# A change to a kernel

A Trainium2 kernel in raw Bass for eight cores. Each change is traced through the code before it is run; then its result is given, and at the end why.

## The inputs

From the reference program:

~~~python
kernel_name = 'mk_xattn_seq_d2_seqx_r8_250fe8'
~~~

The reference program's inputs, by name, type and shape, before any split over the cores:

~~~text
x: float32 [4, 256, 256]
ctx_2048: float32 [4, 256, 256]
mask_Bx1xSxS2_ff0: float32 [4, 1, 256, 256]
L0_xattn_ln1_scale: float32 [256]
L0_xattn_ln1_offset: float32 [256]
L0_xattn_wq1: float32 [256, 2048]
L0_xattn_bq1: float32 [2048]
L0_xattn_wk1: float32 [256, 2048]
L0_xattn_bk1: float32 [2048]
L0_xattn_wv1: float32 [256, 2048]
L0_xattn_bv1: float32 [2048]
L0_xattn_wo1: float32 [2048, 256]
L0_xattn_bo1: float32 [256]
L0_xattn_bias_k1: float32 [1, 1, 16, 128]
L0_xattn_bias_v1: float32 [1, 1, 16, 128]
L0_xattn_ln2_scale: float32 [256]
L0_xattn_ln2_offset: float32 [256]
L0_xattn_wq2: float32 [256, 2048]
L0_xattn_bq2: float32 [2048]
L0_xattn_wk2: float32 [256, 2048]
L0_xattn_bk2: float32 [2048]
L0_xattn_wv2: float32 [256, 2048]
L0_xattn_bv2: float32 [2048]
L0_xattn_wo2: float32 [2048, 256]
L0_xattn_bo2: float32 [256]
L0_xattn_bias_k2: float32 [1, 1, 16, 128]
L0_xattn_bias_v2: float32 [1, 1, 16, 128]
L0_xattn_ln_mlp_scale: float32 [256]
L0_xattn_ln_mlp_offset: float32 [256]
L0_xattn_w_fc1: float32 [256, 1024]
L0_xattn_b_fc1: float32 [1024]
L0_xattn_w_fc2: float32 [1024, 256]
L0_xattn_b_fc2: float32 [256]
L1_xattn_Wq: float32 [256, 256]
L1_xattn_bq: float32 [256]
L1_xattn_Wk: float32 [256, 64]
L1_xattn_bk: float32 [64]
L1_xattn_Wv: float32 [256, 64]
L1_xattn_bv: float32 [64]
L1_xattn_Wo: float32 [256, 256]
L1_xattn_bo: float32 [256]
L1_xattn_gamma: float32 [256]
L1_xattn_beta: float32 [256]
~~~

## The kernel

This version passes the check below. Parts that the changes do not touch are left out, as marked.

~~~python
from contextlib import ExitStack
import concourse.bass as bass
from concourse import mybir
F32 = mybir.dt.float32
F32R = mybir.dt.float32r
ALU = mybir.AluOpType
ACT = mybir.ActivationFunctionType
AX = mybir.AxisListType
NCORES = 8
P = 128
B, S, D = 4, 256, 256
Q = B * S // NCORES
HALVES = S // Q
KC = D // P
TC = S // P
LN_EPS, L1_EPS = 1e-5, 1e-6
H, K = 16, 128
LAYERS = 2
HG = 2
NG = H // HG
GC = HG * K
GROUPS = LAYERS * NG
LAST = GROUPS - 1
T1 = S + 1
TP = S + 2
NKV = 2 * KC * GC
NPKV = NKV + 2 * GC
NQ, NO = KC * GC, HG * D
RAW_KV, SPLIT_KV = 3, 3
RAW_QO, SPLIT_QO = 3, 2
RING = NG
C_LS, C_LO, C_BK, C_LK, C_LV = H, H + KC, H + 2 * KC, 2 * H + 2 * KC, 3 * H + 2 * KC
NSCALED = H + 2 * KC
NCOL = 4 * H + 2 * KC
KVH, GR, HD = 8, 4, 8
NH = KVH * GR
REP = 4
BIG = 3.0e38
NPR = 3
F = 1024
FC = F // P
C_MLP = LAYERS * NCOL
C_B1 = C_MLP + 2 * KC
C_GQ = C_B1 + FC
NCOLS = C_GQ + KVH
R_BO, R_B2, R_L1BO, R_GAMMA, R_BETA, R_BKV = 0, 2 * D, 3 * D, 4 * D, 5 * D, 6 * D
KVW = 2 * KVH * HD
NROWS = R_BKV + KVW
NGW = KC * D + KC * KVW + GR * D
VW = 2 * KVH * HD
def key_value_jobs(G):
    if G == 0:
        return [("V", 1)], [], [], [], []
    if G < NG - 1:
        return [("K", G + 1), ("V", G + 1)], [], [], [], []
    if G == NG - 1:
        return [("K", 8), ("V", 8)], [("K", 9)], [("V", 9), ("K", 10), ("V", 10)], [("K", 11)], [("V", 11)]
    order = [("K", 12), ("V", 12), ("K", 13), ("V", 13), ("K", 14), ("K", 15), ("V", 14), ("V", 15)]
    return [order[G - NG]], [], [], [], []
def early_splits(G):
    if G < NG:
        return [G + 3]
    return {8: [13], 10: [14], 11: [15]}.get(G, [])
LATE_SPLITS = [11, 12]
def build(nc, x_d, ctx_d, wkv_d, wq_d, wo_d, cols_d, rows_d, mask_d, ident_d, w1_d, w2_d, gw_d, gmask_d, out_d):
    with ExitStack() as es:
        def sb(name, shape, dt=F32):
            return es.enter_context(nc.sbuf_tensor(name, shape, dt))
        def sbs(name, n, shape, dt=F32):
            return [sb(f"{name}{i}", shape, dt) for i in range(n)]
        def bank(name, shape):
            return es.enter_context(nc.psum_tensor(name, shape, F32))
        def sem(name):
            return es.enter_context(nc.semaphore(name))
        def sems(name, n):
            return [sem(f"{name}{i}") for i in range(n)]
        x, xb = sb("x", [P, D]), sb("xb", [P, D])
        ident, cols, rows = sb("ident", [P, P]), sb("cols", [P, NCOLS]), sb("rows", [P, NROWS])
# ... lines 79 to 88 left out
        gw = sb("gw", [P, NGW])
        keys_hi, keys_lo = sb("keys_hi", [P, RING * HG, TP], F32R), sb("keys_lo", [P, RING * HG, TP], F32R)
        lk = sb("lk", [P, LAYERS * H])
        values = sb("values", [P, RING, TC, GC])
        hT = sb("hT", [P, KC, Q])
        Qh, Ql = sbs("Qh", 2, [P, HG, Q], F32R), sbs("Ql", 2, [P, HG, Q], F32R)
        prob = sb("prob", [P, HG, T1])
        PT = sbs("PT", 2, [P, HG, TC, Q])
# ... lines 97 to 102 left out
        kvn, kn_hi = sb("kvn", [P, TC, KVW]), sb("kn_hi", [P, TC, KVH * HD], F32R)
        kn_lo = sb("kn_lo", [P, TC, KVH * HD])
        Kr = sb("Kr", [P, KVH, S])
        KP = sbs("KP", 4, [P, GR, S], F32R) + [
            w[:, :].rearrange("p (g t) -> p g t", g=GR) for i in (1, 2) for w in (wkvh[i], wkvl[i])]
        Kx = sb("Kx", [P, TC, KVH, REP * GR * HD])
        W4 = sb("W4", [P, KC, KVH, REP, GR * HD])
        QT = sb("QT", [P, KVH, Q], F32R)
        gnmax = sb("gnmax", [P, KVH, GR])
        gsum, grsum, table_use = sb("gsum", [P, KVH, GR]), sb("grsum", [P, KVH, GR]), sb("table_use", [P, 1])
        NPT = TC * GR * Q
        key_space = [k[:, :, :].rearrange("p h t -> p (h t)") for k in (keys_hi, keys_lo)]
        gPTh, gPTl = ([space[:, i * NPT:(i + 1) * NPT] for i in range(2)] for space in key_space)
        Vp = [space[:, 2 * NPT:2 * NPT + KVH * (VW + HD)] for space in key_space]
        scale_rows = prob[:, :, :].rearrange("p h t -> p (h t)")[:, 0:GR * VW].rearrange(
            "p (g r k d) -> p g r k d", g=GR, r=2, k=KVH)
        out_scale, Og = (pt[:, :, :, :].rearrange("p h t q -> p (h t q)") for pt in PT)
        w1 = wkv_ring[:, 0:KC * F].rearrange("p (k f) -> p k f", k=KC)
        w2 = wkv_ring[:, KC * F:KC * F + FC * D].rearrange("p (f d) -> p f d", f=FC)
        gprob = [wqo_ring[:, i * GR * S:(i + 1) * GR * S].rearrange("p (g t) -> p g t", g=GR) for i in range(NPR)]
# ... lines 123 to 125 left out
        Qb, Ob = bank("Qb", [P, 512]), bank("Ob", [P, 512])
        Sb = [bank(f"Sb{i}", [P, 512]) for i in range(2)]
        PTb, Wb = bank("PTb", [P, HG, TC, Q]), bank("Wb", [P, 512])
# ... lines 129 to 145 left out
        q_done, q_hi, q_lo, scored, max_done = (sem(n) for n in ("q_done", "q_hi", "q_lo", "scored", "max_done"))
# ... lines 147 to 151 left out
        gkv_done, kvn_ready, kn_hi_done, kn_lo_done = (
            sem(n) for n in ("gkv_done", "kvn_ready", "kn_hi_done", "kn_lo_done"))
        kx_ready, kx_turned, kr_out, kp_ready = (sem(n) for n in ("kx_ready", "kx_turned", "kr_out", "kp_ready"))
        vp_zeroed, vp_hi, vp_ready = sem("vp_zeroed"), sem("vp_hi"), sem("vp_ready")
        bq_scaled, w4_ready, xT_done, xT_out = sem("bq_scaled"), sem("w4_ready"), sem("xT_done"), sem("xT_out")
        table_used = sem("table_used")
        gq_done, gq_hi, gq_lo = sem("gq_done"), sem("gq_hi"), sem("gq_lo")
        g_scored, g_masked, g_exp, g_turned = sem("g_scored"), sem("g_masked"), sem("g_exp"), sem("g_turned")
        gpt_hi, gpt_lo, g_pv, g_rsum = sem("gpt_hi"), sem("gpt_lo"), sem("g_pv"), sem("g_rsum")
        scale_spread, scale_turned, scale_out = sem("scale_spread"), sem("scale_turned"), sem("scale_out")
        og_ready, last_done = sem("og_ready"), sem("last_done")
        centered, shifted, stored = sem("centered"), sem("shifted"), sem("stored")
        block = es.enter_context(nc.Block())
        def col(layer, c, n=1):
            return cols[:, layer * NCOL + c:layer * NCOL + c + n]
        def landed(J):
            return wkv_in[J % RAW_KV], (J // RAW_KV + (1 if J % RAW_KV else 0)) * 16
        def wk_at(w, kc, h):
            return w[:, kc * GC + h * K:kc * GC + (h + 1) * K]
        def wv_at(w, kc):
            return w[:, KC * GC + kc * GC:KC * GC + (kc + 1) * GC]
        def over_columns(col_ap, n, width):
            return col_ap.rearrange("p (n o) -> p n o", o=1).to_broadcast([P, n, width])
        gq_w = gw[:, 0:KC * D].rearrange("p (k c) -> p k c", k=KC)
        gkv_w = gw[:, KC * D:KC * (D + KVW)].rearrange("p (k c) -> p k c", k=KC)
        go_w = gw[:, KC * (D + KVW):].rearrange("p (g c) -> p g c", g=GR)
        def own_places(t, part):
            return Vp[t].rearrange("p (h c) -> p h c", c=VW + HD)[:, :, part * KVH * HD:part * KVH * HD + HD]
        def query_place(k):
            return [(Wb, 0, 1), (PTb_flat, 0, 2), (Qb, 0, 3), (Qb, 1, 3)][k] if k < 4 else (Ob, k - 4, 4)
        def grouped_scores(k, half):
            if k % 2 == 0:
                return Sb[half]
            return (Kb, Vb)[half][:, :, :].rearrange("p a b -> p (a b)")
        def grouped_turned(t):
            return (PTb[:, :, :, :].rearrange("p a b q -> p (a b) q"), Wb[:, :].rearrange("p (a q) -> p a q", q=Q))[t]
        @block.sync
        def _(sp):
            def load_wkv(J):
                if J == RAW_KV:
                    sp.wait_ge(k_done, 1)
                    sp.wait_ge(v_done, 1)
                elif J > RAW_KV:
                    sp.wait_ge(wkv_lo, J - RAW_KV)
                if J >= RAW_KV:
                    sp.wait_ge(vrow_ready, J - RAW_KV + 1)
                sp.dma_start(wkv[J % RAW_KV], wkv_d[J]).then_inc(wkv_in[J % RAW_KV], 16)
            def load_wq(G):
                if G >= RAW_QO:
                    sp.wait_ge(q_done, G - RAW_QO + 1)
                sp.dma_start(wq[G % RAW_QO], wq_d[G]).then_inc(wq_in[G % RAW_QO], 16)
            def load_wo(G):
                if G >= RAW_QO:
                    sp.wait_ge(wo_lo, G - RAW_QO + 1)
                sp.dma_start(wo[G % RAW_QO], wo_d[G]).then_inc(wo_in[G % RAW_QO], 16)
            half = KC * GC
            sp.dma_start(cT[:, :, :], ctx_d).then_inc(ctx_in, 16)
            sp.dma_start(wkv[0][:, 0:half], wkv_d[0][:, 0:half]).then_inc(wk0_in, 16)
            sp.dma_start(ident[:, :], ident_d).then_inc(ident_in, 16)
            sp.dma_start(cols[:, :], cols_d).then_inc(cols_in, 16)
            sp.dma_start(wkv[0][:, half:NKV], wkv_d[0][:, half:NKV]).then_inc(wv0_in, 16)
            load_wq(0)
            load_wkv(1)
            sp.dma_start(wkv[0][:, NKV:NPKV], wkv_d[0][:, NKV:NPKV]).then_inc(row0_in, 16)
            load_wq(1)
            load_wo(0)
            load_wkv(2)
            load_wkv(3)
            load_wq(2)
            load_wo(1)
            load_wo(2)
            sp.dma_start(gmask[:, :], gmask_d).then_inc(gmask_in, 16)
            sp.dma_start(rows[:, :], rows_d).then_inc(rows_in, 16)
            for J in range(RAW_KV + 1, 12):
                load_wkv(J)
                load_wq(J - 1)
                if J >= RAW_QO + 2:
                    load_wo(J - 2)
            sp.dma_start(gw[:, :], gw_d).then_inc(gw_in, 16)
            load_wkv(12)
            load_wo(10)
            load_wq(11)
            for J in range(13, GROUPS):
                load_wkv(J)
            sp.dma_start(mask[:, :], mask_d).then_inc(mask_in, 16)
            for J in range(12, GROUPS):
                load_wo(J - 1)
                load_wq(J)
            load_wo(LAST)
            sp.wait_ge(wkv_lo, LAST)
            sp.wait_ge(vrow_ready, GROUPS)
            sp.dma_start(w1, w1_d).then_inc(w1_in, 16)
            sp.dma_start(w2, w2_d).then_inc(w2_in, 16)
            sp.wait_ge(shifted, 1)
            sp.dma_start(out_d, y).then_inc(stored, 16)
            sp.wait_ge(stored, 16)
        @block.gpsimd
        def _(pool):
            pool.dma_start(x[:, :], x_d).then_inc(x_in, 16)
            pool.memset(minus_half[:, :], -0.5).then_inc(rstd_step, 1)
            def value_row(J):
                raw = wkv[J % RAW_KV]
                if J:
                    pool.wait_ge(*landed(J))
                if J >= SPLIT_KV:
                    pool.wait_ge(v_out, J - SPLIT_KV + 1)
                pool.tensor_tensor(vrow[J % SPLIT_KV][:, :], raw[:, NKV:NKV + GC], raw[:, NKV + GC:NPKV],
                                   ALU.subtract).then_inc(vrow_ready, 1)
            def split_wkv(J):
                i = J % SPLIT_KV
                pool.wait_ge(wkv_hi, J)
                pool.wait_ge(wkv_lo, J - 1)
                pool.tensor_tensor(wkvl[i][:, :], wkv[J % RAW_KV][:, 0:NKV], wkvh[i][:, :].bitcast(F32),
                                   ALU.subtract).then_inc(wkv_lo, 1)
                value_row(J)
            def learned_keys(layer):
                if layer:
                    pool.wait_ge(scored, NG)
                col2 = over_columns(lk[:, layer * H:(layer + 1) * H], H, 2)
                pool.tensor_copy(keys_hi[:, :, S:TP], col2).then_inc(lk_hi, 1)
                pool.wait_ge(lk_hi, layer + 1)
                pool.tensor_tensor(keys_lo[:, :, S:TP], col2, keys_hi[:, :, S:TP].bitcast(F32),
                                   ALU.subtract).then_inc(lk_ready, 1)
            def deviation(n, eps):
                pool.wait_ge(var_ready, n + 1)
                pool.tensor_scalar(rstd[:, :], mv[:, 1:2], eps, None, ALU.add).then_inc(rstd_step, 1)
                pool.wait_ge(rstd_step, n + 2)
                pool.tensor_tensor(rstd[:, :], rstd[:, :], minus_half[:, :], ALU.pow).then_inc(rstd_ready, 1)
            def residual(n, row):
                pool.wait_ge(rows_in, 16)
                pool.wait_ge(x_in, 16)
                if n:
                    pool.wait_ge(x_new, n)
                pool.tensor_tensor(xb[:, :], x[:, :], rows[:, row:row + D], ALU.add).then_inc(xb_ready, 1)
            def grouped_keys():
                pool.wait_ge(kvn_ready, 1)
                pool.tensor_copy(kn_hi[:, :, :], kvn[:, :, 0:KVH * HD]).then_inc(kn_hi_done, 1)
                pool.wait_ge(kn_hi_done, 1)
                pool.tensor_tensor(kn_lo[:, :, :], kvn[:, :, 0:KVH * HD], kn_hi[:, :, :].bitcast(F32),
                                   ALU.subtract).then_inc(kn_lo_done, 1)
                pool.wait_ge(kn_lo_done, 1)
                for t in range(TC):
# ... lines 294 to 296 left out
                        out = Kx[:, t, :, r * GR * HD:(r + 1) * GR * HD].rearrange("p h (g d) -> p h g d", d=HD)
                        pool.tensor_copy(out, src).then_inc(kx_ready, 1)
            def grouped_values():
                pool.wait_ge(scored, GROUPS)
                for t in range(TC):
                    pool.memset(Vp[t].bitcast(F32), 0.0).then_inc(vp_zeroed, 1)
                pool.wait_ge(vp_zeroed, TC)
                values_of = [kvn[:, t, KVH * HD:KVW].rearrange("p (h d) -> p h d", d=HD) for t in range(TC)]
                for t in range(TC):
                    pool.tensor_copy(own_places(t, 0), values_of[t]).then_inc(vp_hi, 1)
                pool.wait_ge(vp_hi, TC)
                for t in range(TC):
                    pool.tensor_tensor(own_places(t, 1), values_of[t], own_places(t, 0).bitcast(F32),
                                       ALU.subtract).then_inc(vp_ready, 1)
            def key_blocks(k):
                pool.wait_ge(kr_out, k // 2 + 1)
                if k >= 4:
                    pool.wait_ge(k_done, 15)
                    pool.wait_ge(v_done, 15)
                rows_k = Kr[:, k, :].rearrange("p (o t) -> p o t", o=1).to_broadcast([P, GR, S])
                head = gmask[:, :].rearrange("p (g o) -> p g o", o=1).to_broadcast([P, GR, S])
                pool.tensor_tensor(KP[k][:, :, :], rows_k, head, ALU.mult).then_inc(kp_ready, 1)
            deviation(0, LN_EPS)
            pool.wait_ge(cols_in, 16)
            for layer in range(LAYERS):
                pool.tensor_tensor(lk[:, layer * H:(layer + 1) * H], col(layer, C_LK, H), col(layer, C_BK, H),
                                   ALU.subtract).then_inc(lk_step, 1)
            pool.wait_ge(lk_step, LAYERS)
            learned_keys(0)
# ... lines 326 to 346 left out
            for kc in range(KC):
                pool.tensor_copy(W4[:, kc, :, :, :], gq_w[:, kc, :].rearrange("p (k o c) -> p k o c", k=KVH, o=1)
                                 .to_broadcast([P, KVH, REP, GR * HD])).then_inc(w4_ready, 1)
            grouped_values()
            deviation(2, LN_EPS)
# ... lines 352 to 354 left out
            residual(3, R_L1BO)
            for k in range(4, KVH):
                key_blocks(k)
            pool.wait_ge(g_rsum, 1)
            for part in range(2):
                pool.tensor_copy(scale_rows[:, :, part, :, :], grsum[:, :, :].rearrange("p k (g o) -> p g k o", o=1)
                                 .to_broadcast([P, GR, KVH, HD])).then_inc(scale_spread, 1)
            deviation(3, L1_EPS)
        @block.scalar
        def _(act):
            def key_hi(J):
                act.wait_ge(k_done, J + 1)
                if J >= RING:
                    act.wait_ge(scored, J - RING + 1)
                i = J % RING * HG
                act.activation(keys_hi[:, i:i + HG, 0:S], Kb[:, :, :], ACT.Copy).then_inc(k_hi, 1)
            def weights_hi(J):
                act.wait_ge(*landed(J))
                if J > SPLIT_KV:
                    act.wait_ge(k_done, J - SPLIT_KV + 1)
                    act.wait_ge(v_done, J - SPLIT_KV + 1)
                act.activation(wkvh[J % SPLIT_KV][:, :], wkv[J % RAW_KV][:, 0:NKV], ACT.Copy).then_inc(wkv_hi, 1)
            def output_weights_hi(G):
                act.wait_ge(wo_in[G % RAW_QO], (G // RAW_QO + 1) * 16)
                if G >= SPLIT_QO:
                    act.wait_ge(wo_done, G - SPLIT_QO + 1)
                act.activation(woh[G % SPLIT_QO][:, :], wo[G % RAW_QO],
                               ACT.Copy).then_inc(wo_hi, 1)
            def query_hi(G):
                layer, g = divmod(G, NG)
                act.wait_ge(q_done, G + 1)
                if G >= 2:
                    act.wait_ge(scored, G - 1)
                for h in range(HG):
                    ins = act.activation(Qh[G % 2][:, h, :], Qb[:, h * Q:(h + 1) * Q], ACT.Identity,
                                         bias=col(layer, g * HG + h))
                ins.then_inc(q_hi, 1)
            def output_hi(G):
                layer, g = divmod(G, NG)
                act.wait_ge(pv_done, G + 1)
                if G >= 2:
                    act.wait_ge(wo_done, G - 1)
                for h in range(HG):
                    out = Of[:, h, :] if G == LAST else Oh[G % 2][:, h, :]
                    ins = act.activation(out, Ob[:, h * Q:(h + 1) * Q], ACT.Identity,
                                         bias=col(layer, C_LV + g * HG + h))
                ins.then_inc(o_hi, 1)
            def exps(G):
                act.wait_ge(max_done, G + 1)
                act.wait_ge(p_turned, G)
                for h in range(HG):
                    act.activation(prob[:, h, :], Sb[h][:, 0:T1], ACT.Exp, bias=nmax[:, h:h + 1],
                                   accum_out=sums[:, h:h + 1]).then_inc(exp_done, 1)
            def turned_out(G):
                act.wait_ge(p_turned, G + 1)
                if G >= 2:
                    act.wait_ge(pv_done, G - 1)
                act.activation(PT[G % 2][:, :, :, :], PTb[:, :, :, :], ACT.Copy).then_inc(pt_out, 1)
            def h_turned(n, scale, offset):
                act.wait_ge(xn_turned, n + 1)
                act.activation(hT[:, 0, :], Qb[:, 0:Q], ACT.Identity, scale=cols[:, scale:scale + 1],
                               bias=cols[:, offset:offset + 1]).then_inc(h_out, 1)
# ... lines 417 to 425 left out
            def grouped_keys_out(n):
                act.wait_ge(kx_turned, n + 1)
                act.activation(Kr[:, 2 * n:2 * n + 2, :], (Kb, Vb)[n % 2][:, :, :], ACT.Copy).then_inc(kr_out, 1)
# ... lines 429 to 456 left out
            for f in range(FC):
                act.wait_ge(hid_done, f // 4 + 1)
                act.activation(gel[:, f, :], (Kb, Vb)[f // 4][:, :, :].rearrange("p a b -> p (a b)")
                               [:, f % 4 * Q:(f % 4 + 1) * Q], ACT.Gelu,
                               bias=cols[:, C_B1 + f:C_B1 + f + 1]).then_inc(gelu_done, 1)
            act.activation(table_use[:, :], ident[:, 0:1], ACT.Exp).then_inc(table_used, 1)
            act.wait_ge(xT_done, 1)
            act.activation(hT[:, 0, :], Qb[:, 0:Q], ACT.Copy, scale=HD ** -0.5).then_inc(xT_out, 1)
            act.wait_ge(bq_scaled, 1)
            def grouped_query_hi(k):
                bank_k, i, n = query_place(k)
                act.wait_ge(gq_done, n)
                act.activation(QT[:, k, :], bank_k[:, i * Q:(i + 1) * Q], ACT.Identity,
                               bias=cols[:, C_GQ + k:C_GQ + k + 1]).then_inc(gq_hi, 1)
            for k in range(4):
                grouped_query_hi(k)
            def grouped_exps(k):
                for g in range(GR):
                    act.wait_ge(g_masked, 2 * k + g // 2 + 1)
                    ins = act.activation(gprob[k % NPR][:, g, :], gprob[k % NPR][:, g, :], ACT.Exp, scale=-1.0,
                                         bias=gnmax[:, k, g:g + 1], accum_out=gsum[:, k, g:g + 1])
                ins.then_inc(g_exp, 1)
            for k in range(KVH + 1):
                if k < KVH:
                    grouped_exps(k)
                if k == 0:
                    for j in range(4, KVH):
                        grouped_query_hi(j)
                if k:
                    for t in range(TC):
                        act.wait_ge(g_turned, TC * (k - 1) + t + 1)
                        if k >= 3:
                            act.wait_ge(g_pv, k - 2)
                        act.activation(gPTh[(k - 1) % 2][:, t * GR * Q:(t + 1) * GR * Q].rearrange("p (g q) -> p g q", q=Q),
                                       grouped_turned(t), ACT.Copy).then_inc(gpt_hi, 1)
            act.wait_ge(scale_turned, 1)
            act.activation(out_scale, Sb[0][:, :], ACT.Copy).then_inc(scale_out, 1)
        @block.vector
        def _(dve):
            def value_out(J):
                dve.wait_ge(v_done, J + 1)
                dve.wait_ge(vrow_ready, J + 1)
                if J >= RING:
                    dve.wait_ge(pv_done, J - RING + 1)
                row = vrow[J % SPLIT_KV][:, :].rearrange("p (o c) -> p o c", o=1).to_broadcast([P, TC, GC])
                dve.tensor_tensor(values[:, J % RING, :, :], Vb[:, :, :], row, ALU.add).then_inc(v_out, 1)
            def row_max(G):
                dve.wait_ge(scored, G + 1)
                dve.wait_ge(exp_done, HG * G)
                for h in range(HG):
                    ins = dve.tensor_reduce(nmax[:, h:h + 1], Sb[h][:, 0:T1], AX.X, ALU.max, negate=True)
                ins.then_inc(max_done, 1)
            def normalize(G):
                dve.wait_ge(exp_done, HG * (G + 1))
                dve.reciprocal(rsum[:, :], sums[:, :]).then_inc(rsum_done, 1)
                dve.wait_ge(rsum_done, G + 1)
                for h in range(HG):
                    ins = dve.tensor_scalar(prob[:, h, 0:S], prob[:, h, 0:S], rsum[:, h:h + 1], None, ALU.mult)
                ins.then_inc(normed, 1)
            def key_lo(J):
                dve.wait_ge(k_hi, J + 1)
                i = J % RING * HG
                dve.tensor_tensor(keys_lo[:, i:i + HG, 0:S], Kb[:, :, :], keys_hi[:, i:i + HG, 0:S].bitcast(F32),
                                  ALU.subtract).then_inc(k_lo, 1)
            def query_lo(G):
                layer, g = divmod(G, NG)
                dve.wait_ge(q_hi, G + 1)
                for h in range(HG):
                    ins = dve.scalar_tensor_tensor(
                        out=Ql[G % 2][:, h, :], in0=Qb[:, h * Q:(h + 1) * Q], scalar=col(layer, g * HG + h),
                        in1=Qh[G % 2][:, h, :].bitcast(F32), op0=ALU.add, op1=ALU.subtract)
                ins.then_inc(q_lo, 1)
            def output_lo(G):
                layer, g = divmod(G, NG)
                dve.wait_ge(o_hi, G + 1)
                for h in range(HG):
                    ins = dve.scalar_tensor_tensor(
                        out=Ol[G % 2][:, h, :], in0=Ob[:, h * Q:(h + 1) * Q], scalar=col(layer, C_LV + g * HG + h),
                        in1=Oh[G % 2][:, h, :].bitcast(F32), op0=ALU.add, op1=ALU.subtract)
                ins.then_inc(o_lo, 1)
            def output_weights_lo(G):
                dve.wait_ge(wo_hi, G + 1)
                dve.tensor_tensor(wol[G % SPLIT_QO][:, :], wo[G % RAW_QO],
                                  woh[G % SPLIT_QO][:, :].bitcast(F32), ALU.subtract).then_inc(wo_lo, 1)
            def moments(n):
                dve.bn_stats(stats[:, :], x[:, :]).then_inc(ln_step, 1)
                dve.wait_ge(ln_step, n + 1)
                dve.bn_aggr(mv[:, :], stats[:, :]).then_inc(var_ready, 1)
            def normal(n):
                dve.wait_ge(rstd_ready, n + 1)
                dve.tensor_scalar(xn[:, :], x[:, :], mv[:, 0:1], rstd[:, :], ALU.subtract,
                                  ALU.mult).then_inc(xn_ready, 1)
            def h_turned_half(n, scale, offset):
                dve.wait_ge(xn_turned, n + 1)
                dve.tensor_scalar(hT[:, 1, :], Ob[:, 0:Q], cols[:, scale + 1:scale + 2], cols[:, offset + 1:offset + 2],
                                  ALU.mult, ALU.add).then_inc(h_out1, 1)
            def add_residual(n, psum):
                dve.wait_ge(xb_ready, n)
                dve.tensor_tensor(x[:, :], psum, xb[:, :], ALU.add).then_inc(x_new, 1)
                dve.wait_ge(x_new, n)
# ... lines 557 to 575 left out
            for G in range(GROUPS):
# ... lines 577 to 591 left out
                if G == NG:
                    dve.wait_ge(gkv_done, 1)
                    dve.wait_ge(rows_in, 16)
                    row = rows[:, R_BKV:NROWS].rearrange("p (o c) -> p o c", o=1).to_broadcast([P, TC, KVW])
                    dve.tensor_tensor(kvn[:, :, :], Vb[:, :, 0:KVW], row, ALU.add).then_inc(kvn_ready, 1)
                if G % NG == NG - 1:
                    n = G // NG + 1
# ... lines 599 to 622 left out
            dve.wait_ge(xT_done, 1)
            dve.tensor_scalar(hT[:, 1, :], Ob[:, 0:Q], HD ** -0.5, None, ALU.mult).then_inc(xT_out1, 1)
            def grouped_query_lo(k):
                bank_k, i, n = query_place(k)
                dve.wait_ge(gq_hi, sum(query_place(j)[2] <= n for j in range(KVH)))
                lower = slice(P // 2, P)
                dve.scalar_tensor_tensor(
                    out=QT[lower, k, :], in0=bank_k[lower, i * Q:(i + 1) * Q], scalar=cols[lower, C_GQ + k:C_GQ + k + 1],
                    in1=QT[lower, k, :].bitcast(F32), op0=ALU.add, op1=ALU.subtract).then_inc(gq_lo, 1)
            for k in range(2):
                grouped_query_lo(k)
            dve.wait_ge(mask_in, 16)
            def mask_and_max(k):
                for half in range(2):
                    dve.wait_ge(g_scored, 2 * k + half + 1)
                    if k >= NPR:
                        dve.wait_ge(g_turned, 2 * (k - NPR) + 2)
                    for g in range(2 * half, 2 * half + 2):
                        ins = dve.tensor_tensor_reduce(
                            out=gprob[k % NPR][:, g, :], in0=grouped_scores(k, half)[:, g % 2 * S:(g % 2 + 1) * S],
                            in1=mask[:, :], scale=-1.0, scalar=BIG, op0=ALU.add, op1=ALU.min,
                            accum_out=gnmax[:, k, g:g + 1])
                    ins.then_inc(g_masked, 1)
            def turned_lo(k):
                for t in range(TC):
                    dve.wait_ge(gpt_hi, TC * k + t + 1)
                    part = slice(t * GR * Q, (t + 1) * GR * Q)
                    dve.tensor_tensor(gPTl[k % 2][:, part].rearrange("p (g q) -> p g q", q=Q), grouped_turned(t),
                                      gPTh[k % 2][:, part].bitcast(F32).rearrange("p (g q) -> p g q", q=Q),
                                      ALU.subtract).then_inc(gpt_lo, 1)
            mask_and_max(0)
            for k in range(2, 4):
                grouped_query_lo(k)
            mask_and_max(1)
            for k in range(KVH):
                if k + 2 < KVH:
                    mask_and_max(k + 2)
                if k == 0:
                    for j in range(4, KVH):
                        grouped_query_lo(j)
                if k == KVH - 2:
                    dve.wait_ge(g_exp, KVH)
                    dve.reciprocal(grsum[:, :, :], gsum[:, :, :]).then_inc(g_rsum, 1)
                turned_lo(k)
            dve.wait_ge(g_pv, KVH)
            dve.wait_ge(scale_out, 1)
            dve.tensor_tensor(Og, Ob[:, :], out_scale, ALU.mult).then_inc(og_ready, 1)
            dve.wait_ge(last_done, 1)
            add_residual(4, Wb[:, 0:D])
            moments(3)
            dve.wait_ge(var_ready, 4)
            dve.scalar_tensor_tensor(out=y, in0=x[:, :], scalar=mv[:, 0:1], in1=rows[:, R_GAMMA:R_GAMMA + D],
                                     op0=ALU.subtract, op1=ALU.mult).then_inc(centered, 1)
            dve.wait_ge(centered, 1)
            dve.wait_ge(rstd_ready, 4)
            dve.scalar_tensor_tensor(out=y, in0=y, scalar=rstd[:, :], in1=rows[:, R_BETA:R_BETA + D],
                                     op0=ALU.mult, op1=ALU.add).then_inc(shifted, 1)
        @block.tensor
        def _(pe):
            def three(out, w, m, first, final):
                (w_hi, w_lo), (m_hi, m_lo) = w, m
                pe.matmul(out, w_lo, m_hi, start=first, stop=False)
                pe.matmul(out, w_hi, m_lo, start=False, stop=False)
                return pe.matmul(out, w_hi, m_hi, start=False, stop=final)
# ... lines 687 to 702 left out
            def key_job(J):
                i = J % SPLIT_KV
                pe.wait_ge(wkv_lo, J)
                pe.wait_ge(k_lo, J)
                for h in range(HG):
                    for kc in range(KC):
                        ins = three(Kb[:, h, :], [wk_at(w[i], kc, h) for w in (wkvh, wkvl)],
                                    [c[:, kc, :] for c in (cTh, cTl)], kc == 0, kc == KC - 1)
                ins.then_inc(k_done, 1)
            def value_job(J):
                i = J % SPLIT_KV
                pe.wait_ge(wkv_lo, J)
                pe.wait_ge(v_out, J)
                for t in range(TC):
                    for kc in range(KC):
                        ins = three(Vb[:, t, :], [c[:, kc, t * P:(t + 1) * P] for c in (cTh, cTl)],
                                    [wv_at(w[i], kc) for w in (wkvh, wkvl)], kc == 0, kc == KC - 1)
                ins.then_inc(v_done, 1)
            def jobs(which):
                for kind, J in which:
                    (key_job if kind == "K" else value_job)(J)
            def query(G):
                pe.wait_ge(wq_in[G % RAW_QO], (G // RAW_QO + 1) * 16)
                if G >= 1:
                    pe.wait_ge(q_lo, G)
                for h in range(HG):
                    for kc in range(KC):
                        ins = pe.matmul(Qb[:, h * Q:(h + 1) * Q], wk_at(wq[G % RAW_QO], kc, h), hT[:, kc, :],
                                        start=(kc == 0), stop=(kc == KC - 1))
                ins.then_inc(q_done, 1)
            def scores(G):
                pe.wait_ge(q_lo, G + 1)
                pe.wait_ge(k_lo, G + 1)
                pe.wait_ge(lk_ready, G // NG + 1)
                if G >= 1:
                    pe.wait_ge(exp_done, HG * G)
                for h in range(HG):
                    ins = three(Sb[h][:, 0:TP], [q[G % 2][:, h, :] for q in (Qh, Ql)],
                                [k[:, G % RING * HG + h, :] for k in (keys_hi, keys_lo)], True, True)
                ins.then_inc(scored, 1)
            def turn_probs(G):
                pe.wait_ge(normed, G + 1)
                if G >= 1:
                    pe.wait_ge(pt_out, G)
                for h in range(HG):
                    for t in range(TC):
                        ins = pe.transpose(PTb[:, h, t, :], prob[:, h, t * P:(t + 1) * P], ident[:, :])
                ins.then_inc(p_turned, 1)
            def sum_values(G):
                pe.wait_ge(pt_out, G + 1)
                pe.wait_ge(v_out, G + 1)
                if G >= 1:
                    pe.wait_ge(o_lo, G)
                for h in range(HG):
                    for t in range(TC):
                        ins = pe.matmul(Ob[:, h * Q:(h + 1) * Q], values[:, G % RING, t, h * K:(h + 1) * K],
                                        PT[G % 2][:, h, t, :], start=(t == 0), stop=(t == TC - 1))
                ins.then_inc(pv_done, 1)
# ... lines 761 to 777 left out
            def turn_rows(src, done):
                for kc, out in enumerate((Qb, Ob)):
                    ins = pe.transpose(out[:, 0:Q], src[:, kc * P:(kc + 1) * P], ident[:, :])
                ins.then_inc(done, 1)
            def turn_x(n):
                pe.wait_ge(xn_ready, n + 1)
                turn_rows(xn, xn_turned)
# ... lines 785 to 845 left out
            pe.wait_ge(w1_in, 16)
            pe.wait_ge(q_lo, GROUPS)
            turn_x(2)
            pe.wait_ge(h_out, 3)
# ... lines 850 to 867 left out
            pe.wait_ge(w4_ready, KC)
            def grouped_query(k):
                bank_k, i, n = query_place(k)
                for kc in range(KC):
                    ins = pe.matmul(bank_k[:, i * Q:(i + 1) * Q], W4[:, kc, k, :, :].rearrange("p r c -> p (r c)"),
                                    hT[:, kc, :], start=(kc == 0), stop=(kc == KC - 1))
                if k == KVH - 1 or query_place(k + 1)[2] > n:
                    ins.then_inc(gq_done, 1)
            for k in range(4):
                grouped_query(k)
            def grouped_score(k):
                if k >= 2:
                    pe.wait_ge(g_masked, 2 * (k - 1))
                pe.wait_ge(kp_ready, k + 1)
                pe.wait_ge(gq_lo, k + 1)
                for half in range(2):
                    out = grouped_scores(k, half)
                    pe.matmul(out[:, :], QT[:, k, :], KP[k][:, 2 * half:2 * half + 2, :].rearrange("p g t -> p (g t)"),
                              start=True, stop=True).then_inc(g_scored, 1)
            grouped_score(0)
            grouped_score(1)
            for k in range(4, KVH):
                grouped_query(k)
            def grouped_turn(k):
                pe.wait_ge(g_exp, k + 1)
                for t in range(TC):
                    if k:
                        pe.wait_ge(gpt_lo, TC * (k - 1) + t + 1)
                    for g in range(GR):
                        ins = pe.transpose(grouped_turned(t)[:, g, :], gprob[k % NPR][:, g, t * P:(t + 1) * P],
                                           ident[:, :])
                    ins.then_inc(g_turned, 1)
            def grouped_sums(k):
                for t in range(TC):
                    pe.wait_ge(gpt_lo, TC * k + t + 1)
                    for part in (gPTh, gPTl):
                        ins = pe.matmul(Ob[:, :], Vp[t][:, k * VW:(k + 1) * VW],
                                        part[k % 2][:, t * GR * Q:(t + 1) * GR * Q],
                                        start=(k == 0 and t == 0 and part is gPTh),
                                        stop=(k == KVH - 1 and t == TC - 1 and part is gPTl))
                ins.then_inc(g_pv, 1)
            for k in range(KVH):
                if k + 2 < KVH:
                    grouped_score(k + 2)
                grouped_turn(k)
                if k == 1:
                    pe.wait_ge(gq_lo, KVH)
                    pe.wait_ge(vp_ready, TC)
                if k:
                    grouped_sums(k - 1)
            pe.wait_ge(g_masked, 2 * KVH)
            pe.wait_ge(scale_spread, 2)
            for g in range(GR):
                ins = pe.transpose(Sb[0][:, g * Q:(g + 1) * Q], scale_rows[:, g, :, :, :].rearrange("p r k d -> p (r k d)"),
                                   ident[:, :])
            ins.then_inc(scale_turned, 1)
            grouped_sums(KVH - 1)
            pe.wait_ge(og_ready, 1)
            for g in range(GR):
                ins = pe.matmul(Wb[:, 0:D], Og[:, g * Q:(g + 1) * Q], go_w[:, g, :], start=(g == 0), stop=(g == GR - 1))
            ins.then_inc(last_done, 1)
def kernel(**inputs):
    import numpy as np
    import concourse.bacc as bacc
    from concourse.bass_utils import run_bass_kernel_spmd as run
    def f(name):
        return np.ascontiguousarray(inputs[name])
    def feature_major(w):
        return w.reshape(KC, P, -1).transpose(1, 0, 2)
    def rows(v):
        return np.broadcast_to(v.reshape(1, -1), (P, v.size))
    wkv, wq, wo, cols = [], [], [], []
    for i in (1, 2):
        L = "L0_xattn_"
# ... lines 942 to 951 left out
    cols += [f("L0_xattn_ln_mlp_scale").reshape(KC, P).T, f("L0_xattn_ln_mlp_offset").reshape(KC, P).T,
             f("L0_xattn_b_fc1").reshape(FC, P).T,
             np.tile(f("L1_xattn_bq").reshape(KVH, GR * HD).T, (REP, 1))]
# ... lines 955 to 957 left out
    shared = {
# ... lines 959 to 964 left out
        "w1": feature_major(f("L0_xattn_w_fc1")),
        "w2": f("L0_xattn_w_fc2").reshape(FC, P, D).transpose(1, 0, 2),
        "gw": np.concatenate([feature_major(f("L1_xattn_Wq")).reshape(P, -1), kv_w.reshape(P, -1),
                              np.tile(f("L1_xattn_Wo").reshape(KVH, GR, HD, D).transpose(0, 2, 1, 3)
                                      .reshape(KVH * HD, -1), (2, 1))], 1),
        "gmask": (np.arange(P)[:, None] // HD % GR == np.arange(GR)).astype(np.float32),
    }
    shared = {n: np.ascontiguousarray(a) for n, a in shared.items()}
    per_core = []
    for core in range(NCORES):
# ... lines 975 to 983 left out
    args = [nc.dram_tensor(n + "_dram", {**shared, **per_core[0]}[n].shape, F32, kind="ExternalInput").ap()
            for n in order]
    out = nc.dram_tensor("out_dram", (Q, D), F32, kind="ExternalOutput").ap()
# ... lines 987 to 991 left out
~~~

## The check

Each version is built for the chip and then run in the instruction-level simulator with its race detector on. The run must end, and the outputs must be finite and agree with the reference within bounds. A version can fail by a data race, a semaphore race, a deadlock, NaN or inf, wrong values, a read of memory that it has not written, or a refusal by the build. The simulator fills memory that was never written with NaN and refuses most reads of bytes that still belong to an earlier tile.

## Change 1, to the kernel above

~~~diff
--- before.py
+++ after.py
@@ -46,8 +46,10 @@
 R_BO, R_B2, R_L1BO, R_GAMMA, R_BETA, R_BKV = 0, 2 * D, 3 * D, 4 * D, 5 * D, 6 * D
 KVW = 2 * KVH * HD
 NROWS = R_BKV + KVW
-NGW = KC * D + KC * KVW + GR * D
-VW = 2 * KVH * HD
+NA = 2
+K4 = KVH // NA
+VC = K4 * HD
+NGW = KC * D + KC * KVW + NA * D
 def key_value_jobs(G):
     if G == 0:
         return [("V", 1)], [], [], [], []
@@ -108,15 +110,16 @@
         Kx = sb("Kx", [P, TC, KVH, REP * GR * HD])
         W4 = sb("W4", [P, KC, KVH, REP, GR * HD])
         QT = sb("QT", [P, KVH, Q], F32R)
+        Vz = sbs("Vz", TC, [P, KVH * VC + VC])
         gnmax = sb("gnmax", [P, KVH, GR])
         gsum, grsum, table_use = sb("gsum", [P, KVH, GR]), sb("grsum", [P, KVH, GR]), sb("table_use", [P, 1])
         NPT = TC * GR * Q
-        key_space = [k[:, :, :].rearrange("p h t -> p (h t)") for k in (keys_hi, keys_lo)]
-        gPTh, gPTl = ([space[:, i * NPT:(i + 1) * NPT] for i in range(2)] for space in key_space)
-        Vp = [space[:, 2 * NPT:2 * NPT + KVH * (VW + HD)] for space in key_space]
-        scale_rows = prob[:, :, :].rearrange("p h t -> p (h t)")[:, 0:GR * VW].rearrange(
-            "p (g r k d) -> p g r k d", g=GR, r=2, k=KVH)
-        out_scale, Og = (pt[:, :, :, :].rearrange("p h t q -> p (h t q)") for pt in PT)
+        values_flat = values[:, :, :, :].rearrange("p j t c -> p (j t c)")
+        gPT = [values_flat[:, (i + 1) * NPT:(i + 2) * NPT].rearrange("p (t c) -> p t c", t=TC) for i in range(2)]
+        scale_rows = prob[:, :, :].rearrange("p h t -> p (h t)")[:, 0:NA * P].rearrange(
+            "p (a g k d) -> p a g k d", a=NA, g=GR, k=K4)
+        out_scale, Og = (pt[:, :, :, :].rearrange("p h t q -> p (h t q)")[:, 0:NA * Q].rearrange(
+            "p (a q) -> p a q", a=NA) for pt in PT)
         w1 = wkv_ring[:, 0:KC * F].rearrange("p (k f) -> p k f", k=KC)
         w2 = wkv_ring[:, KC * F:KC * F + FC * D].rearrange("p (f d) -> p f d", f=FC)
         gprob = [wqo_ring[:, i * GR * S:(i + 1) * GR * S].rearrange("p (g t) -> p g t", g=GR) for i in range(NPR)]
@@ -152,12 +155,12 @@
         gkv_done, kvn_ready, kn_hi_done, kn_lo_done = (
             sem(n) for n in ("gkv_done", "kvn_ready", "kn_hi_done", "kn_lo_done"))
         kx_ready, kx_turned, kr_out, kp_ready = (sem(n) for n in ("kx_ready", "kx_turned", "kr_out", "kp_ready"))
-        vp_zeroed, vp_hi, vp_ready = sem("vp_zeroed"), sem("vp_hi"), sem("vp_ready")
+        vz_zeroed, vz_ready = sem("vz_zeroed"), sem("vz_ready")
         bq_scaled, w4_ready, xT_done, xT_out = sem("bq_scaled"), sem("w4_ready"), sem("xT_done"), sem("xT_out")
         table_used = sem("table_used")
         gq_done, gq_hi, gq_lo = sem("gq_done"), sem("gq_hi"), sem("gq_lo")
         g_scored, g_masked, g_exp, g_turned = sem("g_scored"), sem("g_masked"), sem("g_exp"), sem("g_turned")
-        gpt_hi, gpt_lo, g_pv, g_rsum = sem("gpt_hi"), sem("gpt_lo"), sem("g_pv"), sem("g_rsum")
+        gpt_out, g_pv, g_rsum = sems("gpt_out", TC), sem("g_pv"), sem("g_rsum")
         scale_spread, scale_turned, scale_out = sem("scale_spread"), sem("scale_turned"), sem("scale_out")
         og_ready, last_done = sem("og_ready"), sem("last_done")
         centered, shifted, stored = sem("centered"), sem("shifted"), sem("stored")
@@ -174,9 +177,12 @@
             return col_ap.rearrange("p (n o) -> p n o", o=1).to_broadcast([P, n, width])
         gq_w = gw[:, 0:KC * D].rearrange("p (k c) -> p k c", k=KC)
         gkv_w = gw[:, KC * D:KC * (D + KVW)].rearrange("p (k c) -> p k c", k=KC)
-        go_w = gw[:, KC * (D + KVW):].rearrange("p (g c) -> p g c", g=GR)
-        def own_places(t, part):
-            return Vp[t].rearrange("p (h c) -> p h c", c=VW + HD)[:, :, part * KVH * HD:part * KVH * HD + HD]
+        go_w = gw[:, KC * (D + KVW):].rearrange("p (a c) -> p a c", a=NA)
+        def own_places(t, a):
+            start = a * K4 * VC
+            return Vz[t][:, start:start + K4 * (VC + HD)].rearrange("p (k c) -> p k c", c=VC + HD)[:, :, 0:HD]
+        def grouped_sum_bank(a):
+            return (Ob, Qb)[a]
         def query_place(k):
             return [(Wb, 0, 1), (PTb_flat, 0, 2), (Qb, 0, 3), (Qb, 1, 3)][k] if k < 4 else (Ob, k - 4, 4)
         def grouped_scores(k, half):
@@ -297,17 +303,13 @@
                         out = Kx[:, t, :, r * GR * HD:(r + 1) * GR * HD].rearrange("p h (g d) -> p h g d", d=HD)
                         pool.tensor_copy(out, src).then_inc(kx_ready, 1)
             def grouped_values():
-                pool.wait_ge(scored, GROUPS)
                 for t in range(TC):
-                    pool.memset(Vp[t].bitcast(F32), 0.0).then_inc(vp_zeroed, 1)
-                pool.wait_ge(vp_zeroed, TC)
-                values_of = [kvn[:, t, KVH * HD:KVW].rearrange("p (h d) -> p h d", d=HD) for t in range(TC)]
+                    pool.memset(Vz[t][:, :], 0.0).then_inc(vz_zeroed, 1)
+                pool.wait_ge(vz_zeroed, TC)
                 for t in range(TC):
-                    pool.tensor_copy(own_places(t, 0), values_of[t]).then_inc(vp_hi, 1)
-                pool.wait_ge(vp_hi, TC)
-                for t in range(TC):
-                    pool.tensor_tensor(own_places(t, 1), values_of[t], own_places(t, 0).bitcast(F32),
-                                       ALU.subtract).then_inc(vp_ready, 1)
+                    v = kvn[:, t, KVH * HD:KVW].rearrange("p (h d) -> p h d", d=HD)
+                    for a in range(NA):
+                        pool.tensor_copy(own_places(t, a), v[:, a * K4:(a + 1) * K4, :]).then_inc(vz_ready, 1)
             def key_blocks(k):
                 pool.wait_ge(kr_out, k // 2 + 1)
                 if k >= 4:
@@ -355,10 +357,11 @@
             residual(3, R_L1BO)
             for k in range(4, KVH):
                 key_blocks(k)
-            pool.wait_ge(g_rsum, 1)
-            for part in range(2):
-                pool.tensor_copy(scale_rows[:, :, part, :, :], grsum[:, :, :].rearrange("p k (g o) -> p g k o", o=1)
-                                 .to_broadcast([P, GR, KVH, HD])).then_inc(scale_spread, 1)
+            for a in range(NA):
+                pool.wait_ge(g_rsum, a + 1)
+                pool.tensor_copy(scale_rows[:, a, :, :, :], grsum[:, a * K4:(a + 1) * K4, :]
+                                 .rearrange("p k (g o) -> p g k o", o=1)
+                                 .to_broadcast([P, GR, K4, HD])).then_inc(scale_spread, 1)
             deviation(3, L1_EPS)
         @block.scalar
         def _(act):
@@ -476,6 +479,15 @@
                     ins = act.activation(gprob[k % NPR][:, g, :], gprob[k % NPR][:, g, :], ACT.Exp, scale=-1.0,
                                          bias=gnmax[:, k, g:g + 1], accum_out=gsum[:, k, g:g + 1])
                 ins.then_inc(g_exp, 1)
+            def grouped_out(k):
+                act.wait_ge(g_turned, TC * k + 1)
+                if k >= 2:
+                    act.wait_ge(g_pv, k - 1)
+                act.activation(gPT[k % 2][:, 0, :].rearrange("p (g q) -> p g q", q=Q), grouped_turned(0),
+                               ACT.Copy).then_inc(gpt_out[0], 1)
+            def scale_copied(a):
+                act.wait_ge(scale_turned, a + 1)
+                act.activation(out_scale[:, a, :], Sb[0][:, a * Q:(a + 1) * Q], ACT.Copy).then_inc(scale_out, 1)
             for k in range(KVH + 1):
                 if k < KVH:
                     grouped_exps(k)
@@ -483,14 +495,9 @@
                     for j in range(4, KVH):
                         grouped_query_hi(j)
                 if k:
-                    for t in range(TC):
-                        act.wait_ge(g_turned, TC * (k - 1) + t + 1)
-                        if k >= 3:
-                            act.wait_ge(g_pv, k - 2)
-                        act.activation(gPTh[(k - 1) % 2][:, t * GR * Q:(t + 1) * GR * Q].rearrange("p (g q) -> p g q", q=Q),
-                                       grouped_turned(t), ACT.Copy).then_inc(gpt_hi, 1)
-            act.wait_ge(scale_turned, 1)
-            act.activation(out_scale, Sb[0][:, :], ACT.Copy).then_inc(scale_out, 1)
+                    grouped_out(k - 1)
+            for a in range(NA):
+                scale_copied(a)
         @block.vector
         def _(dve):
             def value_out(J):
@@ -643,13 +650,20 @@
                             in1=mask[:, :], scale=-1.0, scalar=BIG, op0=ALU.add, op1=ALU.min,
                             accum_out=gnmax[:, k, g:g + 1])
                     ins.then_inc(g_masked, 1)
-            def turned_lo(k):
-                for t in range(TC):
-                    dve.wait_ge(gpt_hi, TC * k + t + 1)
-                    part = slice(t * GR * Q, (t + 1) * GR * Q)
-                    dve.tensor_tensor(gPTl[k % 2][:, part].rearrange("p (g q) -> p g q", q=Q), grouped_turned(t),
-                                      gPTh[k % 2][:, part].bitcast(F32).rearrange("p (g q) -> p g q", q=Q),
-                                      ALU.subtract).then_inc(gpt_lo, 1)
+            def grouped_out(k):
+                dve.wait_ge(g_turned, TC * k + 2)
+                if k >= 2:
+                    dve.wait_ge(g_pv, k - 1)
+                dve.tensor_copy(gPT[k % 2][:, 1, :].rearrange("p (g q) -> p g q", q=Q),
+                                grouped_turned(1)).then_inc(gpt_out[1], 1)
+            def grouped_reciprocals(a):
+                dve.wait_ge(g_exp, (a + 1) * K4)
+                dve.reciprocal(grsum[:, a * K4:(a + 1) * K4, :], gsum[:, a * K4:(a + 1) * K4, :]).then_inc(g_rsum, 1)
+            def grouped_scaled(a):
+                dve.wait_ge(g_pv, (a + 1) * K4)
+                dve.wait_ge(scale_out, a + 1)
+                dve.tensor_tensor(Og[:, a, :], grouped_sum_bank(a)[:, 0:Q], out_scale[:, a, :],
+                                  ALU.mult).then_inc(og_ready, 1)
             mask_and_max(0)
             for k in range(2, 4):
                 grouped_query_lo(k)
@@ -660,15 +674,15 @@
                 if k == 0:
                     for j in range(4, KVH):
                         grouped_query_lo(j)
-                if k == KVH - 2:
-                    dve.wait_ge(g_exp, KVH)
-                    dve.reciprocal(grsum[:, :, :], gsum[:, :, :]).then_inc(g_rsum, 1)
-                turned_lo(k)
-            dve.wait_ge(g_pv, KVH)
-            dve.wait_ge(scale_out, 1)
-            dve.tensor_tensor(Og, Ob[:, :], out_scale, ALU.mult).then_inc(og_ready, 1)
+                if k == K4:
+                    grouped_reciprocals(0)
+                if k == KVH - 1:
+                    grouped_reciprocals(1)
+                grouped_out(k)
+            for a in range(NA):
+                grouped_scaled(a)
             dve.wait_ge(last_done, 1)
-            add_residual(4, Wb[:, 0:D])
+            add_residual(4, Sb[1][:, 0:D])
             moments(3)
             dve.wait_ge(var_ready, 4)
             dve.scalar_tensor_tensor(out=y, in0=x[:, :], scalar=mv[:, 0:1], in1=rows[:, R_GAMMA:R_GAMMA + D],
@@ -892,39 +906,43 @@
                 pe.wait_ge(g_exp, k + 1)
                 for t in range(TC):
                     if k:
-                        pe.wait_ge(gpt_lo, TC * (k - 1) + t + 1)
+                        pe.wait_ge(gpt_out[t], k)
                     for g in range(GR):
                         ins = pe.transpose(grouped_turned(t)[:, g, :], gprob[k % NPR][:, g, t * P:(t + 1) * P],
                                            ident[:, :])
                     ins.then_inc(g_turned, 1)
             def grouped_sums(k):
+                a, j = divmod(k, K4)
                 for t in range(TC):
-                    pe.wait_ge(gpt_lo, TC * k + t + 1)
-                    for part in (gPTh, gPTl):
-                        ins = pe.matmul(Ob[:, :], Vp[t][:, k * VW:(k + 1) * VW],
-                                        part[k % 2][:, t * GR * Q:(t + 1) * GR * Q],
-                                        start=(k == 0 and t == 0 and part is gPTh),
-                                        stop=(k == KVH - 1 and t == TC - 1 and part is gPTl))
+                    pe.wait_ge(gpt_out[t], k + 1)
+                    for g in range(GR):
+                        ins = pe.matmul(grouped_sum_bank(a)[g * VC:(g + 1) * VC, 0:Q], Vz[t][:, k * VC:(k + 1) * VC],
+                                        gPT[k % 2][:, t, g * Q:(g + 1) * Q],
+                                        start=(j == 0 and t == 0), stop=(j == K4 - 1 and t == TC - 1))
                 ins.then_inc(g_pv, 1)
+            def turn_scale(a):
+                pe.wait_ge(scale_spread, a + 1)
+                pe.transpose(Sb[0][:, a * Q:(a + 1) * Q],
+                             scale_rows[:, a, :, :, :].rearrange("p g k d -> p (g k d)"),
+                             ident[:, :]).then_inc(scale_turned, 1)
+            def grouped_output(a):
+                pe.wait_ge(og_ready, a + 1)
+                return pe.matmul(Sb[1][:, 0:D], Og[:, a, :], go_w[:, a, :], start=(a == 0), stop=(a == NA - 1))
             for k in range(KVH):
                 if k + 2 < KVH:
                     grouped_score(k + 2)
                 grouped_turn(k)
                 if k == 1:
                     pe.wait_ge(gq_lo, KVH)
-                    pe.wait_ge(vp_ready, TC)
+                    pe.wait_ge(vz_ready, TC * NA)
                 if k:
                     grouped_sums(k - 1)
             pe.wait_ge(g_masked, 2 * KVH)
-            pe.wait_ge(scale_spread, 2)
-            for g in range(GR):
-                ins = pe.transpose(Sb[0][:, g * Q:(g + 1) * Q], scale_rows[:, g, :, :, :].rearrange("p r k d -> p (r k d)"),
-                                   ident[:, :])
-            ins.then_inc(scale_turned, 1)
+            for a in range(NA):
+                turn_scale(a)
             grouped_sums(KVH - 1)
-            pe.wait_ge(og_ready, 1)
-            for g in range(GR):
-                ins = pe.matmul(Wb[:, 0:D], Og[:, g * Q:(g + 1) * Q], go_w[:, g, :], start=(g == 0), stop=(g == GR - 1))
+            for a in range(NA):
+                ins = grouped_output(a)
             ins.then_inc(last_done, 1)
 def kernel(**inputs):
     import numpy as np
@@ -965,8 +983,8 @@
         "w1": feature_major(f("L0_xattn_w_fc1")),
         "w2": f("L0_xattn_w_fc2").reshape(FC, P, D).transpose(1, 0, 2),
         "gw": np.concatenate([feature_major(f("L1_xattn_Wq")).reshape(P, -1), kv_w.reshape(P, -1),
-                              np.tile(f("L1_xattn_Wo").reshape(KVH, GR, HD, D).transpose(0, 2, 1, 3)
-                                      .reshape(KVH * HD, -1), (2, 1))], 1),
+                              f("L1_xattn_Wo").reshape(NA, K4, GR, HD, D).transpose(2, 1, 3, 0, 4)
+                              .reshape(P, -1)], 1),
         "gmask": (np.arange(P)[:, None] // HD % GR == np.arange(GR)).astype(np.float32),
     }
     shared = {n: np.ascontiguousarray(a) for n, a in shared.items()}
~~~

### Trace

1. The diff in order.
   - Constants: `VW` goes; `NA=2`, `K4=4`, `VC=32`; `NGW` becomes 512+256+512=1280.
   - SBUF: new `Vz` (two of [128,288]); `gPT` in `values`; `scale_rows` becomes 256 columns of `prob`; `out_scale` and `Og` become [128,2,128] views of `PT`.
   - Semaphores: `vz_zeroed`, `vz_ready` and `gpt_out[0..1]` replace the `vp_*` and `gpt_*` ones.
   - Views: `go_w`, `own_places`, `grouped_sum_bank` (Ob, Qb).
   - Pool: `grouped_values` loses its `scored` wait; scale spreading goes by half.
   - Scalar: `grouped_out` copies bank PTb; `scale_copied(a)` reads Sb[0].
   - Vector: `grouped_out` copies bank Wb; reciprocals and scaling by half; the residual reads Sb[1].
   - Tensor: sums into 32-partition strips, `turn_scale(a)` into Sb[0], output into Sb[1].
   - Host: `Wo` is reordered.

2. Space and shapes. `Vz` adds 2×288×4 = 2304 bytes per partition; `gw` loses 512×4 = 2048. The growth is 256 bytes, which likely still fits; no full sum is made here. `values` has 8×2×256 = 4096 columns and `gPT` takes 1024:2048 and 2048:3072, inside it.

3. Does `own_places` put each head where the matmul reads it? For a=0 the slice is 0:160 in rows of 40, so j=0..3 start at 0, 40, 80, 120, which is 32j+8j. For a=1 it is 128:288, starting at 128, 168, 208, 248. Block k is `k*VC:(k+1)*VC`; k=5 reads 160:192, with its values at 168:176, local column 8. k=7 reads 224:256, values 248:256. Each block has only its own eight columns nonzero, and the memset supplies the zeros. Pool waits `vz_zeroed` 2 before copying, and PE waits `vz_ready` 4, the full count of 2×2 copies, so all bytes are written before reading.

4. Does dropping `pool.wait_ge(scored, GROUPS)` expose something later on Pool? It guarded the key space, which `Vz` no longer uses. `key_blocks(4..7)` carries `k_done` 15 and `v_done` 15 itself, covering the last users of weight slots 1 and 2 (J=13, 14). `scale_rows` overwrites `prob` only after `g_rsum` 1, which needs `g_exp` 4 and hence PE grouped scores issued after `turn_probs(15)`; matmuls complete in program order. The printed Pool work still has its waits.

5. Can the writes into `gPT` meet old readers of `values`? The first writes wait for `g_turned` 1 or 2, from PE transposes behind `sum_values(15)`. Those sums had waited for `v_out`, so the old Vector writes are covered too. For reuse, trip k=2 waits `g_pv` 1, so `sums(0)` has finished with buffer 0; k=7 waits 6, so `sums(5)` has finished with buffer 1. `gpt_out[t]` at k+1 then admits `grouped_sums(k)`.

6. Are the strip matmuls sound? For g=3 the output is partitions 96:128, columns 0:128, from a [128,32] stationary and [128,128] moving operand, both fp32. The Trainium skill's TensorE page puts such an output in its own column tile. `start` is true at k=0 and k=4 with t=0, for each g. By the PSUM page a start clears bits on the bank within the quadrants written, so the four groups in Ob keep apart. Accumulation runs over j and t, ending at k=3 and k=7. Ob's queries are drained by `gq_lo` 8 before `sums(0)`; Qb's by the same wait, and `sums(4)` is later.

7. Do layouts agree? Sum rows are g·32+j·8+d. `scale_rows` transposes (g k d) in that order, with `grsum[:, 4a+k, g]` broadcast over d. Host `Wo` goes (a,k,g,d,c) to (g,k,d,a,c), giving 128 rows and 512 columns; `go_w[:, a, :]` takes 256 of them. Values match.

8. Can the loops lock? At k=7 Vector waits `g_exp` 8 before its own `grouped_out(7)`. `exps(7)` needs `g_masked` 16, produced at Vector's k=5 trip, which waits `g_turned` 10, that is turn(4), needing `gpt_out` 4 from trip k=3. `turn(7)` needs `gpt_out[1]` 7, from Vector's k=6 trip. No cycle. The half reciprocals touch columns disjoint from the later `accum_out` writes: k=0..3 against 4..7.

9. PE's new end: `pe.wait_ge(g_masked, 2 * KVH)` clears Sb[0] and Sb[1] of mask readers. Then `turn_scale(0)` writes `Sb[0][:, 0:128]` and raises `scale_turned` to 1. `turn_scale(1)` waits only `pe.wait_ge(scale_spread, a + 1)`, value 2, and writes `Sb[0][:, 128:256]`. On Scalar, `scale_copied(0)` waits `scale_turned` 1 and reads `Sb[0][:, 0:128]`. May that read run while the second transpose writes?

10. Sb[0] is one bank of [128,512] fp32, and both accesses span all four quadrants. `scale_spread` 2 comes from Pool after `g_rsum` 2, from Vector after `g_exp` 8; none of these follows `scale_copied(0)`. PE does not wait on `scale_out` anywhere before `turn_scale(1)`: its `og_ready` wait, which would follow `scale_out`, stands later, in `grouped_output`. In the other direction `scale_copied(0)` needs only the first increment. So the PE write and Scalar read of one bank are unordered both ways. By the PSUM page, disjoint columns do not help: a TensorE write against a ScalarE read in one bank and quadrant collides. The removed code made all four transposes before one increment, so it had no such pair.

11. How likely is the overlap in time? `scale_spread` 2 can already be there while PE is in `turn(7)` and `sums(6)`; then both transposes issue back to back and the read is released between them. `scale_copied(1)` waits for 2 and is safe.

12. Remaining places. `grouped_output(0)` and `(1)` write Sb[1] with no reader until `last_done`. `grouped_scaled(0)` reads Ob after `g_pv` 4, while PE writes Qb, a different bank. PTb is copied only by Scalar and Wb only by Vector, each released through `gpt_out[t]` before the next transposes. `Og` is in `PT[1]`, and its early users are finished.

13. Values, space, waits and layouts close. One fault stands: `turn_scale(1)` writes bank Sb[0] with no order against `scale_copied(0)` reading it. The bytes are disjoint, so wrong numbers need a real collision, but the conflict of accesses is present on the code's ordering alone. The forecast is a failure as a race on a PSUM bank; a much less likely alternative is a build refusal of the 32-column strips.

Verdict before the run: it fails with a data race (chance of passing: 10 in 100).

### Result

The version failed with a data race.

~~~text
PsumBankConflict: PSUM bank conflict (core 0): Activation READ(Sb0) and the earlier PE WRITE(Sb0) both use PSUM bank 4, partitions 0-31, and nothing orders them: the earlier instruction is PE instruction #954 and engine Activation is only synchronized with PE instructions through #953.
Prior Instruction I-2718 :  PE Matmult wait:S[scale_spread]>=2 out=[dt.float32@Sb0_set+128:[[512, 128], [1, 128]]] in=[dt.float32@ident_set:[[128, 128], [1, 128]], dt.float32@prob_set+128:[[514, 128], [1, 128]]] start_tensor_calc=True stop_tensor_calc=True is_transpose=True tile_size=(128, 128) tile_position=(0, 0)  update:S[scale_turned]++1
Current Instruction I-867 : ACT Activation wait:S[scale_turned]>=1 out=[dt.float32@PT0_set:[[512, 128], [1, 128]]] in=[dt.float32@Sb0_set:[[512, 128], [1, 128]], 0, 1, 0] func=ActivationFunctionType.Copy  update:S[scale_out]++1
~~~

## Trying a fix

Steps 9 and 10 found this fault: PE instruction #954, waiting for scale_spread 2, is turn_scale(1), and Activation, released by scale_turned 1 and synchronized only through #953, is scale_copied(0). The second transpose must wait for scale_out 1; moving it to Sb[1] would oppose grouped_output(0).

~~~diff
--- before.py
+++ after.py
@@ -923,4 +923,6 @@
             def turn_scale(a):
                 pe.wait_ge(scale_spread, a + 1)
+                if a:
+                    pe.wait_ge(scale_out, a)
                 pe.transpose(Sb[0][:, a * Q:(a + 1) * Q],
                              scale_rows[:, a, :, :, :].rearrange("p g k d -> p (g k d)"),
~~~

The second transpose now follows the first copy, and scale_copied(1) already follows it through scale_turned 2. The new risk is a deadlock: scale_copied(0) stands behind grouped_out(7), which needs g_turned 15 and g_pv 6, both raised on PE before turn_scale(1), so no cycle forms. The increment to scale_out 2 comes after the new wait. A fault hidden in the last sums or output remains possible, but none shows in the printed waits. Chance of passing: 88 in 100.

The patched version passed the check.

The pass confirms that the added wait orders the two accesses and locks nothing; the patched version was not run on a chip. It cures the fault and keeps the change's halves, but gives up any overlap of the second transpose with `scale_copied(0)`, and holds `grouped_sums(7)` behind that copy. "The second transpose must wait for scale_out 1" is too strong: letting `scale_copied(0)` wait for `scale_turned` 2 would also order them.

## Why change 1 failed

The rule is the checker's and also the Trainium skill's PSUM page: a TensorE write and a ScalarE read in one bank and quadrant collide when they happen at the same time, even at disjoint columns. The checker reports the pair as soon as nothing orders it. The old kernel was protected by one increment after its four transposes. If the two accesses overlap on a chip, it raises an error and the read may be wrong. The failing version was not run on a chip.

The trace in hindsight. The forecast of the trace was right, and for the right cause: steps 9 and 10 decided it and hold. The alternative of a build refusal of the 32-column strips, left open in step 13, is settled for the build: the failing version was built and ran as far as the conflict, and the patched version, with the same strips, passes. Step 7's row order and the values agree with that pass. Step 4 speaks only of the printed Pool work; it did not judge the left-out Pool lines.

To carry over. When one batch of PSUM writes with a single increment is split into several with an increment each, check that no later write to the same bank and quadrant can run beside a reader released by an earlier increment, even at other columns.
